# A change to a kernel

A Trainium2 kernel in raw Bass. Each change is traced through the code before it is run; then its result is given, and at the end why.

## The inputs

From the reference program:

~~~python
kernel_name = 'mk_conv_preact_d4_conv_nhwc256_0eda12'
~~~

The reference program's inputs, by name, type and shape:

~~~text
x: float32 [8, 32, 32, 256]
L0_conv_Wq: float32 [256, 256]
L0_conv_Wk: float32 [256, 256]
L0_conv_Wv: float32 [256, 256]
L0_conv_Wo: float32 [256, 256]
L0_conv_ln_g: float32 [32]
L0_conv_ln_b: float32 [32]
L1_conv_W_up: float32 [1024, 256]
L1_conv_conv_w: float32 [512, 1, 4]
L1_conv_conv_b: float32 [512]
L1_conv_Wq: float32 [128, 4, 4]
L1_conv_Wk: float32 [128, 4, 4]
L1_conv_Wv: float32 [128, 4, 4]
L1_conv_W_i: float32 [8, 1536]
L1_conv_b_i: float32 [8]
L1_conv_W_f: float32 [8, 1536]
L1_conv_b_f: float32 [8]
L1_conv_norm_w: float32 [512]
L1_conv_skip: float32 [512]
L1_conv_W_down: float32 [256, 512]
L2_conv_qkv_w: float32 [768, 256]
L2_conv_qkv_b: float32 [768]
L2_conv_proj_w: float32 [256, 256]
L2_conv_proj_b: float32 [256]
L2_conv_rpb: float32 [8, 13, 13]
L3_conv_w_qkv: float32 [768, 256]
L3_conv_w_qn: float32 [32]
L3_conv_w_kn: float32 [32]
L3_conv_w_wp: float32 [16, 256]
L3_conv_b_wp: float32 [16]
L3_conv_w_on: float32 [256]
L3_conv_w_out: float32 [256, 256]
~~~

## The kernel

This version passes the check below. Parts that the changes do not touch are left out, as marked.

~~~python
import concourse.bass as bass
from concourse import mybir
from contextlib import ExitStack
import numpy as np
F32 = mybir.dt.float32
BF16 = mybir.dt.bfloat16
ALU = mybir.AluOpType
ACT = mybir.ActivationFunctionType
AX = mybir.AxisListType
B, SIDE, C = 8, 32, 256
T = SIDE * SIDE
P = 128
NT = T // P
HALVES = C // P
ROWS = P // SIDE
NH = 8
HD = C // NH
BANK = 512
# ... lines 19 to 22 left out
WIN = 7
NEG = -1.0e30
MASKW = (2 * (NT - 1) * ROWS + ROWS) * SIDE
class Layer:
    def __init__(self, nc, ctx, tag):
        self.nc, self.ctx, self.tag, self.sems = nc, ctx, tag, []
        self.ps = ctx.enter_context(nc.psum_tensor(tag + "_psum", [P, 8 * BANK], F32))
    def sb(self, name, shape, dt=F32):
        return self.ctx.enter_context(self.nc.sbuf_tensor(self.tag + "_" + name, shape, dt))
    def sem(self, name):
        s = self.ctx.enter_context(self.nc.semaphore(self.tag + "_" + name))
        self.sems.append(s)
        return s
# ... lines 36 to 43 left out
        self.sem, self.n = sem, 0
# ... lines 45 to 50 left out
def shape_constants():
# ... lines 52 to 56 left out
    half = 1.0 / 10000.0 ** np.linspace(0.0, 1.0, HD // 2)
    angle = np.repeat(half, 2).astype(f)
    sign = np.where(part % 2 == 0, -1.0, 1.0)[:, None]
    turn = np.tile(angle, P // HD)[:, None] * np.arange(2 * SIDE - 1, dtype=f)[None, :]
    c["rot_table"] = np.concatenate([np.cos(turn), np.sin(turn) * sign], 1).astype(f)
    decay = np.log(1.0 - 2.0 ** (-2.0 - 5.0 * np.arange(NH) / NH))
    rel = np.arange(MASKW // SIDE) - (NT - 1) * ROWS
# ... lines 64 to 66 left out
    by_col = HD ** -0.5 / np.sqrt(line)
    c["decay"] = (np.exp(d[:, None] * decay[None, :, None, None]) * by_col[None, :, None, :]).reshape(P, NH * MASKW).astype(f)
    by_row = np.repeat(1.0 / np.sqrt(line), HD, 0).reshape(HALVES, P, SIDE)
    c["row_scale"] = by_row.transpose(1, 0, 2).reshape(P, HALVES * SIDE).astype(f)
    c["group_mean"] = np.kron(np.eye(P // 8), np.full((8, 8), 1.0 / 8.0)).astype(f)
    c["head_mean"] = np.kron(np.eye(P // HD), np.full((HD, HD), 1.0 / HD)).astype(f)
# ... lines 73 to 83 left out
    c["strip_pick"] = np.kron(np.eye(IT), np.ones((32, 1))).astype(f)
# ... lines 85 to 117 left out
def groupnorm(nc, L, g, x_in, xn, bank, b, load=None):
    with nc.Block() as block:
# ... lines 120 to 124 left out
        def _(dve):
# ... lines 126 to 135 left out
            nc.vector.tensor_tensor(g.mv[:, :, 1], g.mv[:, :, 1], g.sq[:, :], ALU.add).then_inc(g.chan, 1)
# ... lines 137 to 141 left out
            nc.vector.tensor_scalar(g.sq[:, :], g.sq[:, :], 0.0, 1e-5, ALU.max, ALU.add).then_inc(g.var, 1)
# ... lines 143 to 146 left out
            for hf in range(HALVES):
                i = nc.vector.tensor_scalar(xn[:, hf, :], x_in[:, hf, :], g.rstd[:, hf:hf + 1],
                                            g.shift[:, hf:hf + 1], ALU.mult, ALU.add)
# ... lines 150 to 156 left out
        def _(act):
            act.wait_ge(g.var, 1)
            nc.scalar.activation(g.root[:, :], g.sq[:, :], ACT.Sqrt).then_inc(g.sd, 1)
class Norm:
    def __init__(self, L, v):
# ... lines 162 to 173 left out
        self.var = L.sem("gn_variance")
# ... lines 175 to 189 left out
class Split:
    Q = ((0, 1, 2), (0, 0, 1))
    K = ((0, 0, 0), (1, 2, 1))
    ROWS = 3 * HD
    SLOTS = 4
    def __init__(self, L, parts=None):
# ... lines 196 to 221 left out
    def sync(self, nc, sp, scores_ready):
        for h in range(NH):
            sp.wait_ge(self.part_ready, 6 * (h // 4 + 1))
            if h >= self.SLOTS:
                sp.wait_ge(scores_ready, NT * (h - self.SLOTS + 1))
            r = (h % 4) * HD
            for side, stack, which in ((0, self.q, self.Q), (1, self.k, self.K)):
                for m in range(2):
                    for j, part in enumerate(which[m]):
                        sp.dma_start(stack[j * HD:(j + 1) * HD, h % self.SLOTS, m, :],
                                     self.parts[part][r:r + HD, side * HALVES + h // 4, :]
# ... lines 233 to 254 left out
    def region(self, name):
        c0 = self.first + self.where(name)[0] * self.width
        return self.ps[:, c0:c0 + self.width]
# ... lines 258 to 271 left out
class Groups:
    def __init__(self, L, xT):
# ... lines 274 to 280 left out
        self.var = L.sb("gn_var", [P, HALVES])
# ... lines 282 to 298 left out
    def combine(self, nc, dve, step):
# ... lines 300 to 305 left out
        nc.vector.tensor_tensor(self.mv[:, :, 1], self.mv[:, :, 1], self.sqm[:, :], ALU.add).then_inc(self.got_moments, 1)
# ... lines 307 to 312 left out
    def collect(self, nc, dve, ring, b):
# ... lines 314 to 316 left out
        nc.vector.tensor_scalar(self.negm[:, :], src[:, :, 0], -1.0, 0.0, ALU.mult,
                                ALU.add).then_inc(ring.took(("gn", b)), 1)
    def variance(self, nc, pool, step, ring, b):
        ring.is_taken(pool, ("gn", b))
        step(pool, nc.gpsimd.tensor_tensor(self.var[:, :], self.gm[:, :, 0], self.gm[:, :, 0], ALU.mult))
        step(pool, nc.gpsimd.tensor_tensor(self.var[:, :], self.gm[:, :, 1], self.var[:, :], ALU.subtract))
        nc.gpsimd.tensor_scalar(self.var[:, :], self.var[:, :], 0.0, 1e-5, ALU.max, ALU.add).then_inc(self.got_var, 1)
    def root(self, nc, act, b):
        act.wait_ge(self.got_var, b + 1)
        nc.scalar.activation(self.rstd[:, :], self.var[:, :], ACT.Ln).then_inc(self.got_log, 1)
        act.wait_ge(self.got_log, b + 1)
        nc.scalar.activation(self.rstd[:, :], self.rstd[:, :], ACT.Exp, scale=-0.5).then_inc(self.got_root, 1)
    def apply(self, nc, pool, xn, b, hf, s=slice(0, T)):
        return nc.gpsimd.tensor_scalar(xn[:, hf, s], self.x(b)[:, hf, s], self.negm[:, hf:hf + 1], self.rstd[:, hf:hf + 1],
                                       ALU.add, ALU.mult)
TILE = 4
KEYS = TILE + WIN - 1
NKEY = KEYS * KEYS
BANDS = SIDE // TILE
STEP = 4
STEPS = T // TILE ** 2 // STEP
QUADS = 2 * NT
HALF_BATCHES = HALVES * B
def layer0_fill(H, n):
    b, g = H // HALVES, H % HALVES
    if n == 9 and g == 0 and b + 1 < B:
# ... lines 343 to 350 stand in the diff
    for H in range(HALF_BATCHES):
        for n in range(QUADS):
            order += [("s", H * QUADS + n, 0), ("s", H * QUADS + n, 1)] + layer0_fill(H, n)
    return order + [("var", HALF_BATCHES - 1), ("out", B - 1, 0), ("out", B - 1, 1)]
def layer0(nc, A, x, y, added):
    with ExitStack() as ctx:
        L = Layer(nc, ctx, "l0")
        PS = L.ps
        ring = Ring(L, layer0_order(), 3, 0, T)
        vstep, pstep = Chain(L.sem("vstep")), Chain(L.sem("pstep"))
        wq = L.sb("wq", [P, HALVES, C])
        wk = L.sb("wk", [P, HALVES, C])
        wv = L.sb("wv", [P, HALVES, C])
        wo = L.sb("wo", [P, HALVES, C])
        table = L.sb("rot_table", [P, 2 * (2 * SIDE - 1)])
        row_scale = L.sb("row_scale", [P, HALVES, SIDE])
        decay = L.sb("decay", [P, NH, MASKW])
        head_mean = L.sb("head_mean", [P, P])
        ln_g = L.sb("ln_g", [P, 1])
        ln_b = L.sb("ln_b", [P, 1])
        ones = L.sb("ones", [P, HD])
        wmean = L.sb("wv_mean", [P, HALVES, NH])
        xT = [L.sb(f"xT{s}", [P, HALVES, T]) for s in range(2)]
# ... lines 374 to 383 stand in the diff
        square = L.sb("square", [P, T])
# ... lines 385 to 391 stand in the diff
        res_loaded, stored = L.sem("res_loaded"), L.sem("stored")
        def wview(w):
            return w.rearrange("(k p) n -> p k n", p=P)
        load_all(nc, L, [
            (wq[:, :, :], wview(A["L0_WqT"])), (wk[:, :, :], wview(A["L0_WkT"])),
            (wv[:, :, :], wview(A["L0_WvT"])), (wo[:, :, :], wview(A["L0_WoT"])),
            (norm.group_mean[:, :], A["group_mean"]), (head_mean[:, :], A["head_mean"]),
            (table[:, :], A["rot_table"]), (row_scale[:, :, :].rearrange("p g r -> p (g r)"), A["row_scale"]),
            (ln_g[:, :], A["L0_ln_g"]), (ln_b[:, :], A["L0_ln_b"]),
        ])
        with nc.Block() as block:
            @block.vector
            def _(dve):
                nc.vector.memset(ones[:, :], 1.0)
                heads = wv[:, :, :].rearrange("p k (h d) -> p k h d", d=HD)
                vstep(dve, nc.vector.tensor_reduce(wmean[:, :, :], heads, axis=AX.X, op=ALU.add))
                vstep(dve, nc.vector.tensor_scalar(wmean[:, :, :], wmean[:, :, :], 1.0 / HD, 0.0, ALU.mult, ALU.add))
                vstep(dve, nc.vector.tensor_tensor(heads, heads, wmean[:, :, :].unsqueeze(3).to_broadcast([P, HALVES, NH, HD]),
                                                   ALU.subtract))
        L.barrier_and_clear()
        vstep.restart()
        def by_row(ap):
            return ap.rearrange("p (r c) -> p r c", c=SIDE)
        def turned(k, a):
            t = table[:, k * (2 * SIDE - 1) + a * SIDE // 2:(k + 1) * (2 * SIDE - 1)]
            return bass.AP(t.tensor, t.offset, [t.ap[0], [1, SIDE // 2], [1, SIDE]])
        HALVED = ("q", "k", "var", "out")
        halved_before = {}
        for name in layer0_order():
            if name[0] in HALVED:
                halved_before[name] = len(halved_before)
# ... lines 423 to 435 stand in the diff
                def load(b):
                    sp.dma_start(norm.x(b)[:, :, :], x[b, :, :, :]).then_inc(norm.loaded[b % 2], 16)
                load(0)
                for g in range(HALVES):
                    sp.dma_start(decay[:, 4 * g:4 * g + 4, :].rearrange("p h n -> p (h n)"),
                                 A["decay"][:, 4 * g * MASKW:4 * (g + 1) * MASKW]).then_inc(decay_loaded[g], 16)
                load(1)
                for b in range(B + 1):
                    if b > 0 and b + 1 < B:
                        ring.is_full(sp, ("v", 2 * b - 1))
                        load(b + 1)
                    for m in range(HALVES if b > 0 else 0):
# ... lines 448 to 455 left out
            def _(pe):
                def fill(name):
# ... lines 458 to 470 left out
                    elif kind == "v":
                        ring.may_fill(pe, name)
                        for t in range(NT):
                            i = project_tokens(nc, out[:, t * P:(t + 1) * P], xT[b % 2], wv[:, :, g * P:(g + 1) * P], t)
                    elif kind == "var":
# ... lines 476 to 493 left out
                def scores(H, n):
                    N, g, m, J = quad(H, n)
                    if n == 0:
                        pe.wait_ge(rot_done, 2 * (H + 1))
                    for p in range(2):
# ... lines 499 to 501 left out
                        for a in range(2):
                            r = (2 * p + a) * HD
                            i = nc.tensor.matmul(out[:, a * BANK:(a + 1) * BANK], qk[r:r + HD, g, 1, J * P:(J + 1) * P],
                                                 qk[r:r + HD, g, 0, m * BANK:(m + 1) * BANK], start=True, stop=True)
                        i.then_inc(ring.filled(name), 1)
                def weigh(N):
                    H, n = N // QUADS, N % QUADS
                    N, g, m, J = quad(H, n)
                    if n == 0:
                        ring.is_taken(pe, ("v", H))
                    if J == 0 and N > 0:
                        pe.wait_ge(o_copied, N // NT)
                    for p in range(2):
                        ring.is_taken(pe, ("s", N, p))
                    for a in range(4):
                        h = 4 * g + a
# ... lines 518 to 530 stand in the diff
                for H in range(HALF_BATCHES):
# ... lines 532 to 547 stand in the diff
            @block.vector
            def _(dve):
                def half_full(name, a):
                    if a == 0:
                        dve.wait_ge(half_filled, halved_before[name] + 1)
                    else:
                        ring.is_full(dve, name)
# ... lines 555 to 566 stand in the diff
                def variance(H):
                    name, g = ("var", H), H % HALVES
                    dve.wait_ge(den_ready, 2 * (H + 1))
                    for a in range(2):
                        half_full(name, a)
                        s = slice(a * BANK, (a + 1) * BANK)
                        i = nc.vector.scalar_tensor_tensor(D[:, g, s], D[:, g, s], 1e-5, ring.region(name)[:, s], ALU.mult, ALU.add)
                    i.then_inc(ring.took(name), 1)
                def normalise(H):
                    g = H % HALVES
                    dve.wait_ge(inv_ready, H + 1)
                    nc.vector.tensor_tensor(O[:, g, :], O[:, g, :], D[:, g, :], ALU.mult).then_inc(y_ready, 1)
                def residual(b, m):
                    name = ("out", b, m)
                    dve.wait_ge(res_loaded, 16 * (HALVES * b + m + 1))
                    for a in range(2):
                        half_full(name, a)
                        s = slice(a * BANK, (a + 1) * BANK)
                        i = nc.vector.tensor_tensor(res[:, s], res[:, s], ring.region(name)[:, s], ALU.add)
                    i.then_inc(ring.took(name), 1)
                def weight(H, n):
                    N, g, m, J = quad(H, n)
                    s0 = (NT - 1 - J) * ROWS * SIDE + m * BANK
                    if N >= 2:
                        dve.wait_ge(weighed, N - 1)
                        dve.wait_ge(sized, N - 1)
# ... lines 593 to 602 left out
                rotate(("q", 0))
                rotate(("k", 0))
                for H in range(HALF_BATCHES):
                    b, g = H // HALVES, H % HALVES
                    for n in range(QUADS):
                        weight(H, n)
                        for name in layer0_fill(H, n):
                            if name[0] in ("q", "k"):
                                rotate(name)
                            elif name[0] == "var":
                                variance(H - 1)
                            elif name[0] == "gn":
                                norm.collect(nc, dve, ring, b + 1)
                            elif name[0] == "out":
# ... lines 617 to 623 stand in the diff
                for m in range(HALVES):
                    residual(B - 1, m)
            @block.scalar
            def _(act):
                LN_SET = "natural_log_exp_and_others"
                def values(H):
                    name, g = ("v", H), H % HALVES
                    ring.is_full(act, name)
                    nc.scalar.activation(V[:, :, g * P:(g + 1) * P], ring.region(name).rearrange("p (t c) -> p t c", c=P),
                                         ACT.Copy).then_inc(ring.took(name), 1)
# ... lines 634 to 641 stand in the diff
                        ring.is_taken(act, ("s", N, q))
                    nc.scalar.activation(sizes[:, slot(N), :, :], probs[:, N % 2, :, :], ACT.Abs).then_inc(sized, 1)
                def copy_output(k):
                    g, s = halved(k)
                    act.wait_ge(weighed, (k + 1) * NT)
                    if k % 4 == 2 and k > 4:
                        ring.is_full(act, ("out", k // 4 - 1, 1))
# ... lines 649 to 655 stand in the diff
                    if H > 0:
                        ring.is_full(act, ("var", H - 1))
                    nc.scalar.activation(square[:, :], O[:, H % HALVES, :], ACT.Square).then_inc(squared, 1)
                def inverse(H):
                    g = H % HALVES
                    if g == 1 or H // HALVES + 1 == B:
                        nc.scalar.preload_act_table_set(LN_SET)
                    ring.is_taken(act, ("var", H))
                    nc.scalar.activation(D[:, g, :], D[:, g, :], ACT.Ln).then_inc(log_ready, 1)
                    act.wait_ge(log_ready, H + 1)
                    nc.scalar.activation(D[:, g, :], D[:, g, :], ACT.Exp, scale=-0.5).then_inc(inv_ready, 1)
                def gelu(H):
                    act.wait_ge(y_ready, H + 1)
                    if H % HALVES == 0 and H > 0:
                        ring.is_full(act, ("out", H // HALVES - 1, 1))
                    to = O[:, 1, :] if H % HALVES else g0[:, :]
                    nc.scalar.activation(to, O[:, H % HALVES, :], ACT.Gelu, bias=ln_b[:, :], scale=ln_g[:, :]).then_inc(g_ready, 1)
                nc.scalar.preload_act_table_set(LN_SET)
                norm.root(nc, act, 0)
                values(0)
                for H in range(HALF_BATCHES):
                    b, g = H // HALVES, H % HALVES
                    for n in range(QUADS):
                        if n == 0 and H > 0:
                            copy_output(2 * H - 1)
                        if n == NT:
                            copy_output(2 * H)
                        if n == 5 and H > 0:
                            copy_sums(2 * H - 1)
                        if n == 13:
                            copy_sums(2 * H)
# ... lines 687 to 697 stand in the diff
                            norm.root(nc, act, b + 1)
                copy_output(2 * HALF_BATCHES - 1)
                squares(HALF_BATCHES - 1)
                copy_sums(2 * HALF_BATCHES - 1)
                inverse(HALF_BATCHES - 1)
                gelu(HALF_BATCHES - 1)
            @block.gpsimd
            def _(pool):
                def apply(b):
                    norm.variance(nc, pool, pstep, ring, b)
                    pool.wait_ge(norm.got_root, b + 1)
                    for hf in range(HALVES):
                        norm.apply(nc, pool, norm.x(b), b, hf).then_inc(xn_ready, 1)
                def rotate(name):
                    H = name[1]
                    U, g = 2 * H + (name[0] == "k"), H % HALVES
# ... lines 714 to 724 stand in the diff
                                                    ALU.mult)
                    i.then_inc(rot_done, 1)
                def denominator(k):
                    g, s = halved(k)
                    pool.wait_ge(d_copied, k + 1)
                    pstep(pool, nc.gpsimd.tensor_scalar(D[:, g, s], D[:, g, s], 50000.0, 1.0, ALU.min, ALU.max))
                    nc.gpsimd.tensor_tensor(D[:, g, s], D[:, g, s], D[:, g, s], ALU.mult).then_inc(den_ready, 1)
                def add_pair(p):
# ... lines 733 to 738 stand in the diff
                for H in range(HALF_BATCHES):
                    b, g = H // HALVES, H % HALVES
                    for n in range(QUADS):
                        if n == 5 and H > 0:
# ... lines 743 to 754 stand in the diff
CHUNKS = BANK // P
LAST = UNITS * CHUNKS
D2 = DH + 2
ROOT_EPS = 1e-5 ** 0.5
def layer1_fill(u, t):
    p, n, f = u + 2, u + 1, u - 1
    names = {0: [("z", f, 0), ("z", f, 1), ("g", n)], 1: [("fi", n), ("q", n, 0), ("q", n, 1)], 2: [("r", f, 0), ("r", f, 1), ("tok", n)],
             3: [("up", p, 0), ("up", p, 1), ("down", f)]}[t]
    names = [name for name in names if 0 <= name[1] < UNITS]
    if t == 0 and u % 2 == 0 and u // 2 + 1 < B:
        names.append(("gn", u // 2 + 1))
    return names
# ... lines 767 to 771 left out
        N = u * CHUNKS + t
# ... lines 773 to 778 left out
def layer1(nc, A, x, y, rows_c, rows_e):
    with ExitStack() as ctx:
        L = Layer(nc, ctx, "l1")
        PS = L.ps
        ring = Ring(L, layer1_order(), 3, 0, T)
        vstep, astep, pstep = Chain(L.sem("vstep")), Chain(L.sem("astep")), Chain(L.sem("pstep"))
# ... lines 785 to 804 left out
        ones = L.sb("ones", [P, BANK])
# ... lines 806 to 810 left out
        O = [L.sb(f"O{s}", [P, IT, BANK]) for s in range(2)]
# ... lines 812 to 833 left out
        NV = CHUNKS * 2 * NH
        vals = L.sb("tok_vals", [P, 2, NV + IT * CHUNKS])
        norm = Groups(L, xT)
# ... lines 837 to 854 left out
        def first(N):
            return N % NT == 0
        def last(N):
            return N % NT == NT - 1
        def links(N):
            return N - N // NT
# ... lines 861 to 863 left out
        def e_loads(N):
            return N // 2 + 1 if N % 2 else N // 2 - N // NT
        def by_pair(ap):
            return ap.rearrange("p (a b) n -> p b a n", b=2)
        with nc.Block() as block:
            @block.sync
            def _(sp):
# ... lines 871 to 885 left out
                def store_row(row, to, done, n):
                    for r in range(2):
                        sp.dma_start(to[n % 2].rearrange("(i r) n -> r i n", r=2)[r], row[r::32, :]).then_inc(done, 16)
# ... lines 889 to 943 left out
            def _(pe):
# ... lines 945 to 951 left out
                def fill(name):
# ... lines 953 to 981 left out
                    elif kind == "tok":
# ... lines 983 to 988 left out
                        nc.tensor.matmul(out[:, 0:NV].rearrange("p (t s h) -> p t s h", s=2, h=NH)[:, :, 1, :], ones[:, 0:P],
# ... lines 990 to 1023 left out
                def tokens(N):
# ... lines 1025 to 1027 left out
                    if not last(N):
# ... lines 1029 to 1034 left out
                def weigh(N):
# ... lines 1036 to 1039 left out
                    out = PS[:, (6 + N % 2) * BANK:(7 + N % 2) * BANK]
# ... lines 1041 to 1052 left out
                def sums(N):
# ... lines 1054 to 1057 left out
                    if N < LAST:
# ... lines 1059 to 1066 left out
                        if not last(N):
# ... lines 1068 to 1077 left out
                def fold():
                    G = 2 * NH
                    pe.wait_ge(rest_loaded, 272)
                    for i in range(IT):
                        c0 = 6 * BANK + i * G
                        nc.tensor.matmul(PS[:, c0:c0 + G], back[:, 0, i, :], gw[:, 0, i, :], start=True, stop=False)
                        nc.tensor.matmul(PS[:, c0:c0 + G], back[:, 1, i, :], gw[:, 1, i, :], start=False, stop=True)
                    for i in range(IT):
                        c0 = 6 * BANK + (IT + i) * G
                        nc.tensor.matmul(PS[:, c0:c0 + G], back[:, 2, i, :], gw[:, 2, i, :], start=True, stop=True)
                    for i in range(IT):
                        m = nc.tensor.matmul(PS[:, 7 * BANK + i * P:7 * BANK + (i + 1) * P], back[:, 0, i, :], back[:, 1, i, :],
# ... lines 1090 to 1109 left out
            def _(dve):
# ... lines 1111 to 1118 left out
                def tokens(N):
# ... lines 1120 to 1122 left out
                    if not last(N):
# ... lines 1124 to 1134 left out
                def convolve(n, p, steps):
# ... lines 1136 to 1138 left out
                    for j in range(1, TAPS):
                        for a in range(2):
# ... lines 1141 to 1144 left out
                            m = nc.vector.scalar_tensor_tensor(acc, xm[n % 2][:, i, TAPS - 1 - j:TAPS - 1 - j + BANK],
                                                               conv_w[:, i, TAPS - 1 - j:TAPS - j], acc, ALU.mult, ALU.add)
# ... lines 1147 to 1152 left out
                def rows(n):
# ... lines 1154 to 1163 left out
                    vstep(dve, nc.vector.tensor_tensor_scan(lc[:, :], ones[:, :], R0[:, :], carry[:, 0:1] if n % 2 else 0.0,
                                                            ALU.mult, ALU.add))
# ... lines 1166 to 1174 left out
                def sums(N):
# ... lines 1176 to 1178 left out
                    if N < LAST:
                        if not last(N):
                            U = out[:, 0:IT * D2].rearrange("p (i d) -> p i d", d=D2)
                            if first(N):
                                nc.vector.tensor_copy(state[:, :, :], U).then_inc(state_ready, 1)
                            else:
# ... lines 1185 to 1187 left out
                                nc.vector.tensor_tensor(state[:, :, :], faded[:, :, :], U, ALU.add).then_inc(state_ready, 1)
# ... lines 1189 to 1201 left out
                def variance(f):
                    ring.is_taken(dve, ("ud", 4 * (f + 1)))
                    dve.wait_ge(n_ready, f + 1)
                    nc.vector.scalar_tensor_tensor(VR[f % 2][:, :], NR[f % 2][:, :], 1.0e36, VR[f % 2][:, :], ALU.min,
                                                   ALU.add).then_inc(var_ready, 1)
# ... lines 1207 to 1213 left out
                def skip(f):
                    for i in range(IT):
                        ring.is_taken(dve, ("r", f, i // 2))
                        o = O[f % 2][:, i, :]
                        nc.vector.scalar_tensor_tensor(o, xa[f % 3][:, i, :], cols[:, 1, i:i + 1], o, ALU.mult,
                                                       ALU.add).then_inc(skipped, 1)
# ... lines 1220 to 1226 left out
                def residual(f):
# ... lines 1228 to 1230 left out
                    nc.vector.tensor_tensor(res[f % 2][:, :, :], res[f % 2][:, :, :],
                                            ring.region(name).rearrange("p (m n) -> p m n", m=HALVES), ALU.add).then_inc(ring.took(name), 1)
                def constants():
                    G = 2 * NH
                    nc.vector.memset(eps[:, :], ROOT_EPS * 1e-6)
                    nc.vector.memset(ones[:, :], 1.0)
# ... lines 1237 to 1244 left out
                    vstep(dve, nc.vector.tensor_reduce(wmean[:, :, :], heads, axis=AX.X, op=ALU.add))
                    vstep(dve, nc.vector.tensor_scalar(wmean[:, :, :], wmean[:, :, :], 1.0 / DH, 0.0, ALU.mult, ALU.add))
                    nc.vector.tensor_tensor(heads, heads, wmean[:, :, :].unsqueeze(3).to_broadcast([P, IT, 2, DH]), ALU.subtract)
                    dve.wait_ge(folded, 1)
                    nc.vector.tensor_copy(wg[:, :, 0:G], PS[:, 6 * BANK:6 * BANK + 2 * IT * G].rearrange(
# ... lines 1250 to 1252 left out
                for u, t in layer1_steps():
# ... lines 1254 to 1279 left out
                    if t == 0 and 0 <= f < UNITS:
                        variance(f)
            @block.scalar
            def _(act):
# ... lines 1284 to 1293 left out
                def token_values(n):
# ... lines 1295 to 1300 left out
                    to = vals[:, n % 2, 0:NV].rearrange("p (t s h) -> p t s h", s=2, h=NH)
                    nc.scalar.activation(to[:, :, 0, :], src[:, :, 0, :], ACT.Copy)
                    nc.scalar.activation(to[:, :, 1, :], src[:, :, 1, :], ACT.Exp)
# ... lines 1304 to 1363 left out
                def copy_out(N):
# ... lines 1365 to 1368 left out
                    bank = PS[:, (6 + N % 2) * BANK:(7 + N % 2) * BANK].rearrange("p (i n) -> p i n", n=P)
# ... lines 1370 to 1381 left out
                for u, t in layer1_steps():
# ... lines 1383 to 1410 left out
                    if t == 1 and u % 2 == 0 and u // 2 + 1 < B:
                        norm.root(nc, act, u // 2 + 1)
                        if u == -2:
                            act.wait_ge(folded, 1)
                            nc.scalar.activation(wq[:, :, :].rearrange("p i n -> p (i n)"), PS[:, 7 * BANK:8 * BANK], ACT.Copy,
# ... lines 1416 to 1418 left out
            def _(pool):
# ... lines 1420 to 1423 left out
                def row_args(n):
# ... lines 1425 to 1432 left out
                    pstep(pool, nc.gpsimd.tensor_tensor(fd[:, :], e0, e1, ALU.subtract))
# ... lines 1434 to 1438 left out
                    nc.gpsimd.tensor_tensor(R1[s][:, :], R1[s][:, :], R3[:, :], ALU.add).then_inc(args_ready, 1)
# ... lines 1440 to 1448 left out
                for u, t in layer1_steps():
# ... lines 1450 to 1455 left out
                    if t == 0 and b is not None:
                        norm.variance(nc, pool, pstep, ring, b)
# ... lines 1458 to 1472 left out
class Tiles:
    def __init__(self, L, keys, side, vimg, slots):
# ... lines 1475 to 1486 left out
        self.turned, self.pt_ready, self.weighed = L.sem("turned"), L.sem("pt_ready"), L.sem("weighed")
# ... lines 1488 to 1495 left out
    def scores(self, nc, pe, N, add=None):
# ... lines 1497 to 1500 left out
        if add is not None:
            for g in range(HALVES):
                nc.tensor.matmul(self.ps[64 * g:64 * g + 64, c0:c0 + STEP * NKEY], add[0], add[1], start=True, stop=False)
        for i in range(STEP):
            _, tr, tc = self.tile(N, i)
            r0, k0 = self.start_row(tr), self.start_row(tc)
            for g in range(HALVES):
                image = self.keys[b % 2][:, g, :].rearrange("p (r c) -> p r c", c=self.side)
                m = nc.tensor.matmul(self.ps[64 * g:64 * g + 64, c0 + i * NKEY:c0 + (i + 1) * NKEY],
                                     self.q[:, g, tr * BANDS + tc, :], image[:, r0:r0 + KEYS, k0:k0 + KEYS],
                                     start=add is None, stop=add is None or i == STEP - 1)
        m.then_inc(self.s_ready, 1)
    def turn(self, nc, pe, N):
# ... lines 1514 to 1519 left out
        m.then_inc(self.turned, 1)
    def weigh(self, nc, pe, N):
# ... lines 1522 to 1525 left out
        for i in range(STEP):
            _, tr, tc = self.tile(N, i)
            for g in range(HALVES):
                for a in range(4):
                    h = 4 * g + a
                    out = self.ps[a * HD:(a + 1) * HD, (4 + g) * BANK:(5 + g) * BANK].rearrange("p (r c) -> p r c", c=SIDE)
                    r0 = tr % 4 * TILE
                    m = nc.tensor.matmul(out[:, r0:r0 + TILE, tc * TILE:(tc + 1) * TILE],
                                         self.v[0:NKEY, N % self.slots, i, h * HD:(h + 1) * HD],
                                         self.pt[0:NKEY, N % 2, i * P + h * 16:i * P + (h + 1) * 16], start=True, stop=True)
        m.then_inc(self.weighed, 1)
    def add_and_low(self, nc, dve, N, adds, gain):
        dve.wait_ge(self.s_ready, N + 1)
        if N >= 4:
            dve.wait_ge(self.turned, N - 3)
        for i in range(STEP):
            c0 = N % 2 * BANK + i * NKEY
            nc.vector.tensor_tensor_reduce(out=self.logits[:, N % 4, i, :], in0=self.ps[:, c0:c0 + NKEY], in1=adds(N, i),
                                           scale=-gain, scalar=3.0e38, op0=ALU.add, op1=ALU.min,
# ... lines 1545 to 1548 left out
    def copy_turned(self, nc, dve, N):
        dve.wait_ge(self.turned, N + 1)
        if N >= 2:
            dve.wait_ge(self.weighed, N - 1)
# ... lines 1553 to 1565 left out
    def gather(self, sp, N):
        if N >= self.slots:
            sp.wait_ge(self.weighed, N - self.slots + 1)
# ... lines 1569 to 1596 left out
def layer2(nc, A, x, y, vimg):
    with ExitStack() as ctx:
        L = Layer(nc, ctx, "l2")
        PS = L.ps
        ring = Ring(L, layer2_order(), 2, 6 * BANK, BANK)
        vstep, pstep = Chain(L.sem("vstep")), Chain(L.sem("pstep"))
# ... lines 1603 to 1611 left out
        vs = L.sb("V", [P, NT, C])
        OT = L.sb("OT", [P, HALVES, T])
        norm = Groups(L, xT)
# ... lines 1615 to 1618 left out
        with nc.Block() as block:
# ... lines 1620 to 1731 left out
            def _(dve):
                def to_image(b, u):
# ... lines 1734 to 1736 left out
                    nc.vector.tensor_scalar(keys[b % 2][:, g, half * BANK:(half + 1) * BANK], ring.region(name),
                                            qkv_b[:, HALVES + g:HALVES + g + 1], None, ALU.add).then_inc(ring.took(name), 1)
                def residual(b, half, m):
# ... lines 1740 to 1742 left out
                    nc.vector.scalar_tensor_tensor(norm.x(b)[:, m, s], ring.region(name), proj_b[:, m:m + 1],
                                                   norm.x(b)[:, m, s], ALU.add, ALU.add).then_inc(ring.took(name), 1)
# ... lines 1745 to 1750 left out
                nc.vector.tensor_scalar(qkv_b[:, 0:HALVES], qkv_b[:, 0:HALVES], HD ** -0.5, None, ALU.mult).then_inc(bias_ready, 1)
                vstep(dve, nc.vector.tensor_tensor(bias[:, :, :], bias[:, :, :], window[:, :, :], ALU.add))
# ... lines 1753 to 1775 left out
            def _(act):
                def to_blocks(b, half, g):
                    name = ("q", b, half, g)
                    ring.is_full(act, name)
                    for a in range(4):
                        r = slice(a * HD, (a + 1) * HD)
                        to = w.q[r, g, half * 32:(half + 1) * 32, a * 16:(a + 1) * 16]
                        i = nc.scalar.activation(to, ring.region(name)[r, :].rearrange("p (t q) -> p t q", q=16), ACT.Identity,
                                                 bias=qkv_b[r, g:g + 1], scale=HD ** -0.5)
# ... lines 1785 to 1792 left out
                def copy_out(H):
                    b, half = H // 2, H % 2
                    act.wait_ge(w.weighed, STEPS // 2 * (H + 1))
                    if b > 0:
                        ring.is_full(act, ("out", b - 1, half, 1))
                    for g in range(HALVES):
                        nc.scalar.activation(OT[:, g, half * BANK:(half + 1) * BANK], PS[:, (4 + g) * BANK:(5 + g) * BANK],
# ... lines 1800 to 1830 left out
            def _(pool):
# ... lines 1832 to 1835 left out
                norm.variance(nc, pool, pstep, ring, 0)
# ... lines 1837 to 1839 left out
                for N in range(B * STEPS + 1):
# ... lines 1841 to 1843 left out
                    if b + 1 < B:
                        if n == 1:
                            norm.variance(nc, pool, pstep, ring, b + 1)
# ... lines 1847 to 1858 left out
def layer3_units(n):
# ... lines 1860 to 1862 left out
    return plan.get(n, [])
# ... lines 1864 to 1873 left out
def layer3_order():
    order = [("gn", 0)] + [unit_name(u, -1) for n in range(4, 11) for u in layer3_units(n) if u[0] != "out"]
    order += [("mean", 0, j) for j in range(8)]
    for b in range(B + 1):
        for n in range(STEPS):
            if b < B:
                order += {0: [("vT", b, 0, 0)], 1: [("vT", b, 0, 1), ("vT", b, 1, 0)], 2: [("vT", b, 1, 1)]}.get(n, [])
# ... lines 1881 to 1883 left out
            if b + 1 < B:
                order += [("mean", b + 1, j) for j in range(*MEANS_AT.get(n, (0, 0)))]
# ... lines 1886 to 1890 left out
def layer3(nc, A, x, out, vimg):
    with ExitStack() as ctx:
        L = Layer(nc, ctx, "l3")
        PS = L.ps
        order = layer3_order()
        ring = Ring(L, order, 2, 6 * BANK, BANK)
        silu_at = {name: n for n, name in enumerate(name for name in order if name[0] in ("v", "k", "q", "out"))}
        silu_names = list(silu_at)
        vstep, astep, pstep = Chain(L.sem("vstep")), Chain(L.sem("astep")), Chain(L.sem("pstep"))
# ... lines 1900 to 1918 left out
        vs = L.sb("V", [P, NT, C])
# ... lines 1920 to 1928 left out
        norm = Groups(L, xT)
# ... lines 1930 to 1942 left out
        with nc.Block() as block:
# ... lines 1944 to 2003 left out
            def _(pe):
# ... lines 2005 to 2078 left out
                for N in range(B * STEPS + 10):
# ... lines 2080 to 2102 left out
                    if b + 1 < B:
                        for j in range(*MEANS_AT.get(n, (0, 0))):
# ... lines 2105 to 2110 left out
            def _(dve):
                def silu(name):
                    kind, b = name[0], name[1]
                    if kind == "wp":
# ... lines 2115 to 2118 left out
                        nc.vector.tensor_scalar(wp_in[:, half, :], ring.region(name)[:, 0:P], b_wp[:, 0:1], None,
                                                ALU.add).then_inc(ring.took(name), 1)
# ... lines 2121 to 2124 left out
                    if kind == "v":
                        if b > 0:
                            dve.wait_ge(w.v_stored, 128 * b)
                        to = vs[:, 2 * name[2]:2 * name[2] + 2, :].rearrange("p t c -> p (t c)")
                    elif kind == "k":
# ... lines 2130 to 2132 left out
                        to = image[:, r0:r0 + 16, WIN // 2:WIN // 2 + SIDE]
                    elif kind == "q":
                        if b > 0:
                            dve.wait_ge(q_done, 4 * (b - 1) + 2 * name[2] + name[3] + 1)
                        to = sq_q[:, 2 * name[2] + name[3], :]
                    else:
                        if 4 * b + 2 * name[2] + name[3] >= 2:
                            dve.wait_ge(added, 4 * b + 2 * name[2] + name[3] - 1)
                        to = osq[:, name[3], :]
# ... lines 2142 to 2145 left out
                    nc.vector.scalar_tensor_tensor(to, t, 1.0, src, ALU.add, ALU.mult).then_inc(ring.took(name), 1)
                    if kind == "out":
# ... lines 2148 to 2150 left out
                        nc.vector.scalar_tensor_tensor(norm.x(b)[:, m, s], osq[:, m, :], 0.5, norm.x(b)[:, m, s], ALU.mult,
                                                       ALU.add).then_inc(added, 1)
                def wp_silu(b, half):
                    dve.wait_ge(wp_tanh, 2 * b + half + 1)
                    nc.vector.scalar_tensor_tensor(wp_in[:, half, :], rec[:, half, 0:P], 1.0, wp_in[:, half, :], ALU.add,
# ... lines 2156 to 2163 left out
                def finish(b, half, g):
# ... lines 2165 to 2170 left out
                    nc.vector.tensor_tensor(OT[:, g, s], OT[:, g, s], VT[:, H % 3, g, :], ALU.add).then_inc(z_ready, 1)
                def scale_query(b, j):
# ... lines 2173 to 2177 left out
                    for a in range(4):
                        r = slice(a * HD, (a + 1) * HD)
# ... lines 2180 to 2195 left out
                nc.vector.scalar_tensor_tensor(w_qk[:, 0:1], w_qk[:, 0:1], HD ** -0.5 / GAIN, w_qk[:, 1:2], ALU.mult,
# ... lines 2197 to 2212 left out
                for N in range(B * STEPS + 10):
# ... lines 2214 to 2233 left out
                    if b + 1 < B:
                        if n in (13, 14):
                            scale_query(b + 1, n - 13)
                        for u in range(*KEYS_AT.get(n, (0, 0))):
# ... lines 2238 to 2246 left out
            def _(act):
# ... lines 2248 to 2270 left out
                def squares(b, j):
# ... lines 2272 to 2277 left out
                    to = square[:, j % 3, :]
                    if MEANS[j][0] == "k":
# ... lines 2280 to 2282 left out
                        nc.scalar.activation(to.rearrange("p (r c) -> p r c", c=SIDE), k, ACT.Square).then_inc(sq_ready, 1)
                    else:
                        nc.scalar.activation(to, sq_q[:, number_of(j), :], ACT.Square).then_inc(sq_ready, 1)
# ... lines 2286 to 2307 left out
                def copy_out(b, half):
                    H = 2 * b + half
                    act.wait_ge(w.weighed, STEPS // 2 * (H + 1))
# ... lines 2311 to 2315 left out
                    for g in range(HALVES):
                        bank = PS[:, (4 + g) * BANK:(5 + g) * BANK]
# ... lines 2318 to 2359 left out
                for N in range(B * STEPS + 10):
# ... lines 2361 to 2388 left out
                    if b < B:
                        for k in range(*SOFT_PLAN.get(n, (0, 0))):
# ... lines 2391 to 2395 left out
                    if b + 1 < B:
                        for j in range(*SQUARES_AT.get(n, (0, 0))):
                            squares(b + 1, j)
                    if b + 1 < B:
                        for j in range(*ROOTS_AT.get(n, (0, 0))):
                            root_of_mean(b + 1, j)
            @block.gpsimd
            def _(pool):
                def affine(b):
                    s = b % 2
                    pool.wait_ge(wp_loaded, 256 * (b + 1))
                    pstep(pool, nc.gpsimd.tensor_scalar(sharp[:, s, :], args[:, 1, :], -9.5 / 4, -(9.5 / 2 + 0.5) / 2, ALU.mult, ALU.add))
                    pstep(pool, nc.gpsimd.tensor_scalar(width[:, :], args[:, 0, :], -MAXD / 2, -(MAXD / 2 + 0.5), ALU.mult, ALU.add))
# ... lines 2409 to 2411 left out
                def soft_args(M):
                    if M >= SOFTS:
                        pool.wait_ge(w.l_ready, STEP * (M - SOFTS + 1))
                    for i in range(STEP):
                        b, tr, tc = w.tile(M, i)
                        t = tr * BANDS + tc
                        m = nc.gpsimd.tensor_scalar(soft[:, M % SOFTS, i * NKEY:(i + 1) * NKEY], dist[:, :],
                                                    sharp[:, b % 2, t:t + 1], border[:, b % 2, t:t + 1], ALU.mult, ALU.add)
# ... lines 2420 to 2429 left out
                norm.variance(nc, pool, pstep, ring, 0)
# ... lines 2431 to 2435 left out
                for N in range(B * STEPS + 1):
# ... lines 2437 to 2439 left out
                    if b < B:
                        for k in range(*SOFT_PLAN.get(n, (0, 0))):
                            if b * STEPS + k < B * STEPS:
                                soft_args(b * STEPS + k)
                    if b + 1 < B and n == 2:
                        norm.variance(nc, pool, pstep, ring, b + 1)
# ... lines 2446 to 2462 left out
def kernel(**inputs):
# ... lines 2464 to 2472 left out
    for n in ("ln_g", "ln_b"):
        arrays[f"L0_{n}"] = _np.tile(i[f"L0_conv_{n}"], P // HD)[:, None]
# ... lines 2475 to 2507 left out
    arrays["L3_w_qk"] = _np.stack([_np.tile(i["L3_conv_w_qn"], P // HD), _np.tile(i["L3_conv_w_kn"], P // HD)], 1)
# ... lines 2509 to 2514 left out
~~~

## The check

Each version is built for the chip and then run in the instruction-level simulator with its race detector on. The run must end, and the outputs must be finite and agree with the reference within bounds. A version can fail by a data race, a semaphore race, a deadlock, NaN or inf, wrong values, a read of memory that it has not written, or a refusal by the build. The simulator fills memory that was never written with NaN and refuses most reads of bytes that still belong to an earlier tile. The race detector takes semaphore waits and drains, with what follows from them, as order. Queue order serves between TensorE's matmuls and transposes, except in the row-tile case below; on another engine it does not order a compute instruction's write after an earlier compute instruction's read, whatever the distance. It also counts as data races, when nothing orders them, two engines on one PSUM bank and 32-partition quadrant, reads included; two matmuls from different row tiles of one tiling mode into one bank and quadrant; and two Pool instructions in which different Q7 cores both read or both write the same 16 partitions, the cores being counted from each operand's start partition. A wait on an engine's compute instruction covers its earlier compute instructions. Most reads of SBUF or PSUM bytes last written under another tensor's name are refused, padding included.

## Change 1, to the kernel above

~~~diff
--- before.py
+++ after.py
@@ -343,8 +343,7 @@
         return [("gn", b + 1)]
     if n == (1 if g else 13) and b > 0:
         return [("out", b - 1, g)]
-    late = 2 * g
-    names = {1 + late: [("q", H + 1)], 3 + late: [("k", H + 1)], 5 + late: [("var", H - 1)], 7 + late: [("v", H + 1)]}.get(n, [])
+    names = {3: [("q", H + 1)], 5: [("var", H - 1)], 7: [("k", H + 1)], 11: [("v", H + 1)]}.get(n, [])
     return [name for name in names if 0 <= name[1] < HALF_BATCHES]
 def layer0_order():
     order = [("gn", 0), ("q", 0), ("k", 0), ("v", 0)]
@@ -374,10 +373,10 @@
         norm = Groups(L, xT)
         res = L.sb("res", [P, T])
         qk = L.sb("qk", [P, HALVES, 2, T])
-        sw = L.sb("swapped", [P, 2, T])
+        sw = L.sb("swapped", [P, T])
         V = L.sb("V", [P, NT, C])
         probs = L.sb("probs", [P, 2, 4, BANK])
-        sizes = L.sb("sizes", [P, 5, 4, BANK])
+        sizes = L.sb("sizes", [P, 6, 4, BANK])
         O = L.sb("O", [P, HALVES, T])
         D = L.sb("D", [P, HALVES, T])
         g0 = L.sb("gelu0", [P, T])
@@ -385,7 +384,7 @@
         half_filled = L.sem("half_filled")
         decay_loaded = [L.sem(f"decay_loaded{s}") for s in range(HALVES)]
         xn_ready, sw_ready, rot_done = L.sem("xn_ready"), L.sem("sw_ready"), L.sem("rot_done")
-        sized, weighed, summed = L.sem("sized"), L.sem("weighed"), L.sem("summed")
+        sized, weighed, joined, summed = L.sem("sized"), L.sem("weighed"), L.sem("joined"), L.sem("summed")
         o_copied, d_copied, den_ready = L.sem("o_copied"), L.sem("d_copied"), L.sem("den_ready")
         squared, log_ready, inv_ready, y_ready, g_ready = (L.sem(n) for n in (
             "squared", "log_ready", "inv_ready", "y_ready", "g_ready"))
@@ -423,13 +422,12 @@
         def quad(H, n):
             return H * QUADS + n, H % HALVES, n // NT, n % NT
         def slot(N):
-            return N // 2 % 3 if N % 2 == 0 else 3 + N // 2 % 2
+            return N // 2 % 4 if N % 2 == 0 else 4 + N // 2 % 2
         def pair_added(eng, p):
             eng.wait_ge(added[p % 3], 16 * (p // 3 + 1))
         def halved(k):
             return k // 2 % HALVES, slice(k % 2 * BANK, (k % 2 + 1) * BANK)
-        PAIRS = NT // 2
-        LATE = 3
+        FOURS = NT // 4
         with nc.Block() as block:
             @block.sync
             def _(sp):
@@ -518,13 +516,13 @@
                         i = nc.tensor.matmul(PS[a * HD:(a + 1) * HD, 6 * BANK:7 * BANK], V[:, J, h * HD:(h + 1) * HD],
                                              probs[:, N % 2, a, :], start=(J == 0), stop=(J == NT - 1))
                     i.then_inc(weighed, 1)
-                def add_sizes(p):
-                    pair_added(pe, p)
-                    if p % PAIRS == 0 and p > 0:
-                        pe.wait_ge(d_copied, p // PAIRS)
+                def add_sizes(f):
+                    pe.wait_ge(joined, f + 1)
+                    if f % FOURS == 0 and f > 0:
+                        pe.wait_ge(d_copied, f // FOURS)
                     for a in range(4):
-                        i = nc.tensor.matmul(PS[a * HD:(a + 1) * HD, 7 * BANK:8 * BANK], ones[:, :], sizes[:, slot(2 * p), a, :],
-                                             start=(p % PAIRS == 0), stop=(p % PAIRS == PAIRS - 1))
+                        i = nc.tensor.matmul(PS[a * HD:(a + 1) * HD, 7 * BANK:8 * BANK], ones[:, :], sizes[:, slot(4 * f + 2), a, :],
+                                             start=(f % FOURS == 0), stop=(f % FOURS == FOURS - 1))
                     i.then_inc(summed, 1)
                 for name in layer0_order()[0:4]:
                     fill(name)
@@ -532,16 +530,16 @@
                     for n in range(QUADS):
                         N = H * QUADS + n
                         scores(H, n)
-                        if n % 2 == 0 and N // 2 >= LATE:
-                            add_sizes(N // 2 - LATE)
+                        if n % 4 == 0 and N >= 8:
+                            add_sizes(N // 4 - 2)
                         for name in layer0_fill(H, n):
                             fill(name)
                         if N > 0:
                             weigh(N - 1)
                 last = HALF_BATCHES * QUADS
                 weigh(last - 1)
-                for p in range(last // 2 - LATE, last // 2):
-                    add_sizes(p)
+                for f in range(last // 4 - 2, last // 4):
+                    add_sizes(f)
                 fill(("var", HALF_BATCHES - 1))
                 for m in range(HALVES):
                     fill(("out", B - 1, m))
@@ -555,12 +553,12 @@
                 def rotate(name):
                     H = name[1]
                     U = 2 * H + (name[0] == "k")
-                    if U >= 2:
-                        dve.wait_ge(rot_done, U - 1)
+                    if U >= 1:
+                        dve.wait_ge(rot_done, U)
                     for a in range(2):
                         half_full(name, a)
                         s = slice(a * BANK, (a + 1) * BANK)
-                        nc.vector.stream_shuffle(sw[:, U % 2, s], ring.region(name)[:, s], [p ^ 1 for p in range(32)]).then_inc(sw_ready, 1)
+                        nc.vector.stream_shuffle(sw[:, s], ring.region(name)[:, s], [p ^ 1 for p in range(32)]).then_inc(sw_ready, 1)
                         i = nc.vector.tensor_tensor(by_row(qk[:, H % HALVES, U % 2, s]), by_row(ring.region(name)[:, s]),
                                                     turned(0, a), ALU.mult)
                     i.then_inc(ring.took(name), 1)
@@ -617,7 +615,7 @@
                                 residual(*name[1:])
                         if g == 0 and b + 1 < B and n == 6:
                             norm.moments(nc, dve, vstep, b + 1)
-                        if H > 0 and n == 7 + 2 * g:
+                        if H > 0 and n == 7:
                             normalise(H - 1)
                 variance(HALF_BATCHES - 1)
                 normalise(HALF_BATCHES - 1)
@@ -634,8 +632,8 @@
                 def size(H, n):
                     N, g, m, J = quad(H, n)
                     p = N // 2
-                    if N % 2 == 0 and p >= 3:
-                        act.wait_ge(summed, p - 2)
+                    if N % 2 == 0 and p >= 4:
+                        act.wait_ge(summed if p % 2 else joined, (p - 4) // 2 + 1)
                     if N % 2 == 1 and p >= 2:
                         pair_added(act, p - 2)
                     for q in range(2):
@@ -649,7 +647,7 @@
                     nc.scalar.activation(O[:, g, s], PS[:, 6 * BANK:7 * BANK], ACT.Copy).then_inc(o_copied, 1)
                 def copy_sums(k):
                     g, s = halved(k)
-                    act.wait_ge(summed, (k + 1) * PAIRS)
+                    act.wait_ge(summed, (k + 1) * FOURS)
                     nc.scalar.activation(D[:, g, s], PS[:, 7 * BANK:8 * BANK], ACT.Copy).then_inc(d_copied, 1)
                 def squares(H):
                     act.wait_ge(o_copied, 2 * (H + 1))
@@ -687,11 +685,11 @@
                         size(H, n)
                         if n == 0 and H > 0:
                             squares(H - 1)
-                        if n == 6 + 2 * g and H > 0:
+                        if n == 6 and H > 0:
                             inverse(H - 1)
-                        if n == 7 + 2 * g and H + 1 < HALF_BATCHES:
+                        if n == 11 and H + 1 < HALF_BATCHES:
                             values(H + 1)
-                        if n == 8 + 2 * g and H > 0:
+                        if n == 8 and H > 0:
                             gelu(H - 1)
                         if g == 0 and n == 10 and b + 1 < B:
                             nc.scalar.preload_act_table_set(LN_SET)
@@ -714,11 +712,11 @@
                     for a in range(2):
                         pool.wait_ge(sw_ready, 2 * U + a + 1)
                         s = slice(a * BANK, (a + 1) * BANK)
-                        i = nc.gpsimd.tensor_tensor(by_row(sw[:, U % 2, s]), by_row(sw[:, U % 2, s]), turned(1, a), ALU.mult)
+                        i = nc.gpsimd.tensor_tensor(by_row(sw[:, s]), by_row(sw[:, s]), turned(1, a), ALU.mult)
                     pstep(pool, i)
                     ring.is_taken(pool, name)
                     to = qk[:, g, U % 2, :]
-                    i = nc.gpsimd.tensor_tensor(to, to, sw[:, U % 2, :], ALU.add)
+                    i = nc.gpsimd.tensor_tensor(to, to, sw[:, :], ALU.add)
                     if name[0] == "q":
                         pstep(pool, i)
                         i = nc.gpsimd.tensor_tensor(by_row(to), by_row(to), row_scale[:, g, :].unsqueeze(2).to_broadcast([P, SIDE, SIDE]),
@@ -733,6 +731,11 @@
                     pool.wait_ge(sized, 2 * p + 2)
                     nc.gpsimd.dma_start(sizes[:, slot(2 * p), :, :], sizes[:, slot(2 * p + 1), :, :],
                                         accum_op=ALU.add).then_inc(added[p % 3], 16)
+                def join_pairs(f):
+                    for p in (2 * f, 2 * f + 1):
+                        pair_added(pool, p)
+                    nc.gpsimd.tensor_tensor(sizes[:, slot(4 * f + 2), :, :], sizes[:, slot(4 * f + 2), :, :], sizes[:, slot(4 * f), :, :],
+                                            ALU.add).then_inc(joined, 1)
                 apply(0)
                 rotate(("q", 0))
                 rotate(("k", 0))
@@ -743,12 +746,16 @@
                             denominator(2 * H - 1)
                         if n == 13:
                             denominator(2 * H)
+                        p = H * QUADS // 2 + n // 2
                         if n % 2:
-                            add_pair(H * QUADS // 2 + n // 2)
-                        if n - 2 * g in (1, 3) and H + 1 < HALF_BATCHES:
-                            rotate(("q" if n - 2 * g == 1 else "k", H + 1))
-                        if g == 0 and b + 1 < B and n == 9:
+                            add_pair(p)
+                            if p % 2 == 0 and p > 0:
+                                join_pairs(p // 2 - 1)
+                        if n in (3, 7) and H + 1 < HALF_BATCHES:
+                            rotate(("q" if n == 3 else "k", H + 1))
+                        if g == 0 and b + 1 < B and n == 11:
                             apply(b + 1)
+                join_pairs(HALF_BATCHES * QUADS // 4 - 1)
                 denominator(2 * HALF_BATCHES - 1)
         L.barrier_and_clear()
 UNITS = 2 * B
~~~

### Trace

1. The hunks, in order.
 - `layer0_fill`: q, k, var, v move to n = 3, 7, 5, 11 for both g; ring order changes.
 - Buffers: `sw` becomes [P, T], `sizes` gets 6 slots.
 - Semaphores: `joined` is new.
 - `slot`, `FOURS`: even N uses slots 0-3, odd N slots 4-5.
 - PE `add_sizes(f)`: one sum per two pairs, bank 7, waits on `joined`; issued at n % 4 == 0.
 - DVE `rotate`: single `sw`, waits `rot_done >= U`; `normalise` at n = 7.
 - ACT: `size` waits on `summed` or `joined`; `copy_sums` uses `FOURS`; inverse, values, gelu at n = 6, 11, 8.
 - Pool: `sw` indexing, new `join_pairs`, rotates at n = 3 and 7, `apply(b + 1)` moves from n = 9 to n = 11.

2. Space. `sw` loses 4096 bytes a partition and `sizes` gains 8192, net +4096. The printed tensors: four weights 8192, table 504, row_scale 256, decay 8·1920·4 = 61440, head_mean 512, ones/wmean/ln 200, xT 16384, res 4096, qk 16384, sw 4096, V 8192, probs 16384, sizes 49152, O and D 16384, g0 and square 8192. That comes to 210368 bytes. The Trainium skill gives about 208 KiB usable, so about 2,400 bytes remain for `norm`'s small tensors; the visible ones (`gn_var`, 8 bytes; a 128-wide group mean, 512 bytes) fit. Some `Groups` lines are left out, so the total cannot be closed exactly, but nothing printed exceeds it.

3. Slots of `sizes`. With p = N // 2, slot(2p) = p % 4 and slot(2p+1) = 4 + p % 2. Join f reads slots 2f % 4 and (2f+1) % 4 and writes the latter. Does ACT overwrite a slot too early? p = 4 (N = 8) writes slot 0 after `joined >= 1`, when join 0 has read it. p = 5 (N = 10) writes slot 1 after `summed >= 1`, when PE's sum 0 has read it. p = 6 waits `joined >= 2`, p = 7 waits `summed >= 2`. For odd N, slot 4 + p % 2 waits on pair p − 2's DMA. Each reuse is covered.

4. `join_pairs`. It is a Pool op on SBUF only, legal. `pair_added(pool, p)` for both pairs waits for the complete DMA increments before the read. Could two DMAs on one `added[p % 3]` overlap? At join f, pairs up to 2f + 2 are issued; pair 2f + 3 shares the semaphore with pair 2f and is issued only after the join's wait. Closed on Pool. On ACT, the wait for p − 2 comes before size(2p+1), while DMA p + 1 waits `sized >= 2p + 4`; also closed. Join f + 2 rewriting the same slot follows ACT's rewrite, through `sized` and the DMA wait.

5. PE sums. `add_sizes(f)` is issued at N = 4f + 8 and waits `joined >= f + 1`. Join f is at Pool N = 4f + 5, needing `sized >= 4f + 6`. PE has issued weigh(4f + 6) by then, so DVE and ACT can reach N = 4f + 5. For f = 0: sum at N = 8, join at N = 5. No cycle here. `copy_sums(2H − 1)` waits `summed >= 4H`, met by f = 4H − 1 at n = 4 of H; ACT asks at n = 5. `copy_sums(2H)` waits 4H + 2, met by n = 12; ACT asks at n = 13. The bank 7 restart at f % 2 == 0 waits for `d_copied`. Ordered.

6. Single `sw`. DVE's rotate U waits `rot_done >= U`, so Pool's whole previous rotate, its last `sw` read included, is complete. U = 1 (k of H = 0) waits for 1, met by Pool's rotate of q, which needs only rotate 0 on DVE. At n = 3 and n = 7, Pool's add_pair needs `sized` of that n, which ACT reaches as DVE's weight(n) precedes its rotate. No cycle.

7. Variance chain. DVE's variance(H − 1) at n = 5 needs `den_ready` 2H. Pool's denominator at n = 5 comes before that trip's add_pair and needs ACT's copy_sums at n = 5, which comes before size(5). inverse at n = 6 follows variance, normalise at n = 7 follows inverse, gelu at n = 8 follows normalise. Each producer precedes.

8. The moved `apply`. Question: can ACT's `norm.root(nc, act, b + 1)` at n = 10 still be met? On ACT, in trip n = 10, `size(H, 10)` is issued, then the preload and root. Root begins `act.wait_ge(self.got_var, b + 1)`; with its argument 1 at H = 0, this asks `got_var >= 2`. `apply(0)` gave 1. The second increment is the last line of `Groups.variance`, called in layer 0 only from Pool's `apply(b)`.

9. On Pool, `apply(b + 1)` now stands under `n == 11`, after `if n % 2: add_pair(p)` of the same trip. At H = 0, n = 11: p = 5, and add_pair begins `pool.wait_ge(sized, 2 * p + 2)`, that is `sized >= 12`. `sized` goes up once per `size`, so 12 needs size(0, 0) to size(0, 11). ACT's size(0, 11) belongs to trip 11, after root in trip 10. ACT therefore stops with `sized` = 11 waiting for `got_var` 2, and Pool stops at `sized >= 12` before variance can issue. Before the change, apply at n = 9 followed add_pair(4), which needs `sized >= 10`, available by ACT's trip 9, so root could be met.

10. Could something else raise either semaphore? `sized` is incremented only in `size`, `got_var` only in `variance`. ACT and Pool each issue their streams in program order, and a semaphore wait blocks what follows. `preload_act_table_set` increments neither. The cycle closes at H = 0, on every schedule.

11. Remaining places. values(H + 1) at n = 11 matches the v fill at n = 11. Load b + 1 waits for v of 2b − 1, still the last of q, k, v (3, 7, 11). The final `join_pairs(63)` takes pairs 126 and 127, both issued. No fault there.

12. Forecast: the slot, bank and counter accounting holds; space is tight but the printed sum fits. The one certain fault is step 9: ACT in root at n = 10 and Pool in add_pair at n = 11 wait for each other in the first half batch, long before any output is stored. A hang is expected.

Verdict before the run: it deadlocks (chance of passing: 3 in 100).

### Result

The version deadlocked.

~~~text
DeadlockException: Deadlock detected!
simulate(): machine quiescent with 23 timeline(s) still parked — deadlock:
  Core 0: ACT waits for PL, PL waits for ACT.
  Core 0: ACT is stuck at I-6458 (Activation, kernel.py:326): l0_gn_var_ready (Sem115) is 1 and must be >= 2. PL I-7859 (TensorScalarPtr, kernel.py:323) would add 1, but comes 3 instructions after I-7853, where PL is stuck; 6 more instructions would add to it.
  Core 0: PL is stuck at I-7853 (DMACopy, kernel.py:732): l0_sized (Sem124) is 11 and must be >= 12. ACT I-6464 (Activation, kernel.py:641) would add 1, but comes 3 instructions after I-6458, where ACT is stuck; 244 more instructions would add to it.
  Core 0: SP is stuck at I-123 (DMACopy, kernel.py:451): l0_ring1_taken (Sem107) is 10 and must be >= 37. DVE I-4467 (TensorTensor, kernel.py:597) would add 1, but comes 1 instruction after I-4466, where
~~~

## Trying a fix

Step 9 found this: ACT lacks `l0_gn_var_ready` 2, PL lacks `l0_sized` 12, and the SP entry is cut. The moved `apply(b + 1)` is the fault. Variance must precede `add_pair` at n = 11; n = 9 supplies that after `join_pairs`, leaving ACT's table order alone.

~~~diff
--- before.py
+++ after.py
@@ -754,5 +754,5 @@
                         if n in (3, 7) and H + 1 < HALF_BATCHES:
                             rotate(("q" if n == 3 else "k", H + 1))
-                        if g == 0 and b + 1 < B and n == 11:
+                        if g == 0 and b + 1 < B and n == 9:
                             apply(b + 1)
                 join_pairs(HALF_BATCHES * QUADS // 4 - 1)
~~~

At n = 9 Pool needs only `sized` 10 before variance, so root at n = 10 can proceed. The new join there waits for pairs 2 and 3, already issued. ACT reaches root through `size` at n = 10, whose `summed` wait rests on the join at n = 5. Space is unchanged. The remaining risk is a hidden race in slot reuse or the left-out lines, but the printed counts agree. Chance of passing: 90 in 100.

The patched version passed the check.

The run confirms that the counts now close in every batch and that no race or wrong value appears; the patched version was not run on a chip. It cures the fault, since variance again precedes Pool's wait in trip 11. It gives up the later place for `apply(b + 1)`, so Pool waits for `got_root` at n = 9. Moving ACT's preload and root block to n = 12 is another place to mend, untested.

## Why change 1 failed

The deciding rule comes from the code and the message: an increment queued behind a wait cannot arrive when the increment which that wait needs is itself queued behind the wait for the first. Before the change, Pool issued variance one trip ahead of ACT's root, and that order protected both. A chip should hang too, since the Trainium skill's DMA page puts a DMA's semaphore wait on the issuing sequencer; not run.

The trace in hindsight. Step 9 decided it, with step 8 supplying the `got_var` half and step 10 ruling out other incrementers; these hold. Step 2 rested partly on left-out `Groups` tensors; the build going through to simulation settles that the space fits. The patched version keeps the slots, `joined`, `added`, the single `sw` and the variance chain of steps 3 to 7, and its run raises no objection to them. The trace named no second fault, and the run showed none.

To carry over. When a block of work on one engine is moved to a later trip, list every semaphore it increments and check that no wait now ahead of it on that engine depends on an instruction that stands behind the wait for that increment. Here one helper held both a producer needed early and a consumer that could go late.
